# A change to a kernel

A Trainium2 kernel in raw Bass. Each change is traced through the code before it is run; then its result is given, and at the end why.

## The inputs

The reference program's inputs, by name, type and shape:

~~~text
x: float32 [2, 256, 512]
ctx_1024: float32 [2, 512, 128]
mask_SxS2_ff0: float32 [256, 512]
L0_attn_q_weight: float32 [512, 512]
L0_attn_q_scale: float32 [512]
L0_attn_k_weight: float32 [128, 512]
L0_attn_k_scale: float32 [128]
L0_attn_v_weight: float32 [128, 512]
L0_attn_v_scale: float32 [128]
L0_attn_o_weight: float32 [512, 512]
L0_attn_o_scale: float32 [512]
L0_ffn_qweight: int32 [8, 512, 16]
L0_ffn_lut4: float32 [512, 16]
L0_ffn_lut8: float32 [512, 256]
L0_ffn_bias: float32 [512]
~~~

## The kernel

This version passes the check below. Parts that the changes do not touch are left out, as marked.

~~~python
# ... lines 1 to 3 stand in the diff
F32 = mybir.dt.float32
BF16 = mybir.dt.bfloat16
I32 = mybir.dt.int32
U8 = mybir.dt.uint8
ALU = mybir.AluOpType
ACT = mybir.ActivationFunctionType
AX = mybir.AxisListType
P = 128
B, S, D = 2, 256, 512
T2 = 512
H, G, HD = 32, 8, 16
R = H // G
N = B * S
NT = N // P
DT = D // P
QT = S // P
KV = G * HD
VW = 32
Q_PART = (0, 0, 1, 1, 0, 2)
K_PART = (0, 1, 0, 1, 2, 0)
SLOTS = len(Q_PART)
KR = SLOTS * HD
MX_PARTS = 3
KRM = KR + MX_PARTS
MX_ROWS = MX_PARTS * R
HT = P // HD
EPS = 1e-5
LOWEST = -3.4e38
HUGE = 1e6
SAFE = 1e30
LUT = 16
# ... lines 35 to 38 left out
WORDS = D // BITS
UNITS = 2 * B * G
SM_RING = 3
# ... lines 42 to 61 stand in the diff
def batch(u):
    return u // G % B
def group(u):
    return u % G
def key_tiles(u):
    return (T2 if layer(u) else S) // P
def first_chunk(u):
    return sum(key_tiles(v) for v in range(u))
def fills(u):
    return R * QT if layer(u) else R
# ... lines 72 to 74 left out
    return sum(fills(v) for v in range(u))
def head_rows(g):
    return slice(g * R % HT, g * R % HT + R)
def upcoming(u):
    if u + SCORES_AHEAD < L1:
        return [(u + SCORES_AHEAD, i) for i in range(fills(u + SCORES_AHEAD))]
# ... lines 81 to 86 stand in the diff
        held = []
        for n in range(LUT // 2):
            place, after = (-1, 0) if n == 0 else free_at.pop(0)
            fills_.append((o, n, place, after))
            steps.append(("leaf", o, n, place))
            held.append((0, place))
            while len(held) > 1 and held[-1][0] == held[-2][0]:
                level, source = held.pop()
                into = held.pop()[1]
                merges += 1
                steps.append(("merge", o, level + 1, into, source))
                free_at.append((source, merges))
# ... lines 99 to 120 stand in the diff
    def side_at(c, what, t):
        SIDE[c].append((what, t))
    for b in range(B):
        for n, t in enumerate(range(b * QT, (b + 1) * QT)):
# ... lines 125 to 131 stand in the diff
            side_at(at + (5 + 2 * n) * late, "turn_x2", t)
            side_at(at + (16 + 2 * n) * late, "ffn", t)
    SIDE[first_chunk(UNITS)].sort(key=lambda s: ("norm_x2", "turn_x2", "ffn").index(s[0]))
    for o in range(DT):
# ... lines 136 to 142 stand in the diff
        def sb(name, shape, dt=F32):
            return stack.enter_context(nc.sbuf_tensor(name, shape, dt))
        def sem(name):
            return stack.enter_context(nc.semaphore(name))
        ident = sb("ident", [P, P])
        ones = sb("ones", [P, P])
# ... lines 149 to 151 left out
        woT = sb("woT", [P, DT, D])
        x = sb("x", [P, NT, D])
        O = sb("O", [P, NT, D])
        QA = sb("QA", [P, B, HT, DT, S], BF16)
        KA1 = sb("KA1", [P, G, N], BF16)
        KA2 = sb("KA2", [P, G, B * T2], BF16)
        V1 = sb("V1", [P, NT, G, VW])
        V2 = sb("V2", [P, B * T2 // P, G, VW])
        SM = sb("SM", [P, SM_RING, R * QT, T2])
        PTs = sb("PTs", [P, PT_RING, R * S])
        maskq = sb("maskq", [P, QT, T2])
        mx = sb("mx", [P, MX_RING, R * QT])
        mx_left = sb("mx_left", [P, R * QT])
        rsum = sb("rsum", [P, QT, R, 1])
        masks = sb("masks", [P, DT, PLANES, WORDS, 8], I32)
# ... lines 167 to 179 stand in the diff
        limit = sb("limit", [P, 4])
        guard_tmp = sb("guard_tmp", [P, 2, P])
# ... lines 182 to 191 left out
        wo_raw = free(1, 0, DT * D).rearrange("p (i o) -> p i o", i=DT)
# ... lines 193 to 195 left out
        kf = free(2, 2 * T2, N)
        abs_o = SM[:, 2, DT + 1:DT + 1 + D // S, 0:S]
# ... lines 198 to 204 stand in the diff
                   for flat in (O[:].rearrange("p t d -> p (t d)").bitcast(BF16), x[:].rearrange("p t d -> p (t d)").bitcast(BF16))]
        k_parts = V2[:].rearrange("p a g v -> p (a g v)").bitcast(BF16)[:, 0:3 * N].rearrange("p (s n) -> p s n", s=3)
        c_parts = free(0, 0, DT * D).bitcast(BF16)[:, 0:3 * B * T2].rearrange("p (s n) -> p s n", s=3)
        bit = masks[:].rearrange("p o c w b -> p o c (w b)").bitcast(U8).rearrange("p o c (w b k) -> p o c w k b", w=WORDS, k=4)
        OT = wkvT[:, 0, :]
        x2T = wkvT[:, 1:3, :].rearrange("p a (b n) -> p (a b) n", n=P)
# ... lines 211 to 229 stand in the diff
        ld_planes = sem("ld_planes")
        ld_x = sem("ld_x")
# ... lines 232 to 234 left out
        ld_wo = sem("ld_wo")
# ... lines 236 to 238 left out
        ld_lut = sem("ld_lut")
        const_ready = sem("const_ready")
        pool_own = sem("pool_own")
# ... lines 242 to 251 stand in the diff
        q_ready = sem("q_ready")
        q_out = sem("q_out")
        v_out = sem("v_out")
        q_split = sem("q_split")
        c_split = sem("c_split")
        v2_ready = sem("v2_ready")
# ... lines 258 to 264 stand in the diff
        a_full = sem("a_full")
        sm_ready = sem("sm_ready")
# ... lines 267 to 272 left out
        pm_free = sem("pm_free")
        ps_full = sem("ps_full")
        ps_free = sem("ps_free")
# ... lines 276 to 282 stand in the diff
        y_sent = sem("y_sent")
        block = stack.enter_context(nc.Block())
        def dma_tile(eng, dst, src, s):
            eng.dma_start(dst, src).then_inc(s, 16)
        @block.sync
        def _(sp):
# ... lines 289 to 299 left out
            def send_q(n):
                b, o0, o1 = Q_SENDS[n]
                sp.wait_ge(q_split, 2 + n)
                for s in range(SLOTS):
                    dma_tile(sp, QA[s * HD:(s + 1) * HD, b, :, o0:o1, :], q_parts[b][:, Q_PART[s], o0:o1, :], qa_ready[n])
            sp.wait_ge(q_split, 1)
# ... lines 306 to 308 left out
            sp.wait_ge(qa_ready[-1], 16 * SLOTS)
            dma_tile(sp, x[:], x_tok.rearrange("(t p) d -> p t d", p=P), ld_xn)
            sp.wait_ge(c_split, 1)
            send_k(KA2, c_parts, ka2_ready)
            sp.wait_ge(scales, 4)
            dma_tile(sp, maskq[:], mask.rearrange("(t p) k -> p t k", p=P), ld_mask)
            def rows_of_x1(b, o0, o1, ready):
# ... lines 316 to 322 stand in the diff
                rows_of_x1(b, EARLY * R * HD // P, DT, qa2_rest[b])
            for t in range(NT):
                sp.wait_ge(y_ready, t + 1)
                dma_tile(sp, out[t * P:(t + 1) * P, :], O[:, t, :], y_sent)
            sp.wait_ge(y_sent, 16 * NT)
        @block.gpsimd
        def _(pool):
            own = [0]
            def link(ins):
                own[0] += 1
                ins.then_inc(pool_own, 1)
                pool.wait_ge(pool_own, own[0])
            nc.gpsimd.memset(ones[:], 1.0)
            link(nc.gpsimd.memset(ident[:], 0.0))
            nc.gpsimd.affine_select(out=ident[:], in_=ident[:], compare_op=ALU.not_equal, fill=1.0, base=0,
                                    pattern=[[-1, P]], channel_multiplier=1).then_inc(const_ready, 1)
            link(nc.gpsimd.memset(V1[:], 0.0))
            nc.gpsimd.memset(V1[:, :, :, HD:HD + 1], 1.0).then_inc(const_ready, 1)
            pool.wait_ge(const_ready, 2)
            nc.gpsimd.memset(KA1[KR:KRM], -1.0).then_inc(const_ready, 1)
# ... lines 343 to 348 stand in the diff
                    pool.wait_ge(rows_full, u - 1)
                split_ = [mxb[:, u % 2, :, s * R:(s + 1) * R].rearrange("p q r -> p r q") for s in range(MX_PARTS)]
                whole = mx[:, u % MX_RING, :].rearrange("p (r q) -> p r q", q=QT)
                left = mx_left[:].rearrange("p (r q) -> p r q", q=QT)
                link(nc.gpsimd.tensor_copy(split_[0], whole))
# ... lines 354 to 364 stand in the diff
                link(nc.gpsimd.tensor_copy(c_parts[:, 0], cT))
                yield
# ... lines 367 to 370 left out
                nc.gpsimd.tensor_tensor(c_parts[:, 2], cT, c_parts[:, 1], ALU.subtract).then_inc(c_split, 1)
                yield
                pool.wait_ge(ka1_ready, 16 * SLOTS)
# ... lines 374 to 376 left out
                nc.gpsimd.tensor_copy(V2[:, :, :, 0:HD], cN.rearrange("p (t g d) -> p t g d", g=G, d=HD)).then_inc(v2_ready, 1)
                yield
                pool.wait_ge(signs, 3)
                pool.wait_ge(scales, 4)
# ... lines 381 to 397 stand in the diff
            def keep_x1(t):
                pool.wait_ge(x1_ready, t + 1)
                nc.gpsimd.tensor_copy(x[:, t].rearrange("p (o h d) -> p o h d", o=DT, d=HD), by_dim(O[:, t])).then_inc(x1_kept, 1)
# ... lines 401 to 407 left out
        def _(act):
            own = [0]
            def link(ins):
                own[0] += 1
                ins.then_inc(act_own, 1)
                act.wait_ge(act_own, own[0])
# ... lines 414 to 418 left out
            nc.scalar.activation(wkvT[:], wkv_raw, ACT.Sign).then_inc(signs, 1)
            act.wait_ge(ld_wq, 16)
            nc.scalar.activation(wqT[:], wq_raw, ACT.Sign).then_inc(signs, 1)
            act.wait_ge(scales, 1)
            act.wait_ge(q_ready, 1)
# ... lines 424 to 435 stand in the diff
                    act.wait_ge(pv_done, c - PT_RING + 1)
                for j in range(2):
                    act.wait_ge(t_full, 2 * c + j + 1)
                    nc.scalar.activation(PTs[:, c % PT_RING, j * 512:(j + 1) * 512], PT[:, (2 * c + j) % T_RING, :],
# ... lines 440 to 473 stand in the diff
                rows(u)
            for u in range(UNITS):
                for k in range(key_tiles(u)):
                    exps(u, k)
                    if k == 0 and u + ROWS_AHEAD < L1:
                        rows(u + ROWS_AHEAD)
                    if k == 0 and u >= 1:
# ... lines 481 to 487 stand in the diff
                side(what, t)
        @block.vector
        def _(dve):
            own = [0]
            def link(ins):
                own[0] += 1
                ins.then_inc(dve_own, 1)
                dve.wait_ge(dve_own, own[0])
            def step(ins):
                own[0] += 1
                ins.then_inc(dve_own, 1)
                value = own[0]
                yield
                dve.wait_ge(dve_own, value)
# ... lines 502 to 528 left out
                def step(ins):
                    guards[0] += 1
                    ins.then_inc(guarded, 1)
                    dve.wait_ge(guarded, guards[0])
# ... lines 533 to 583 left out
            def output_scales():
                dve.wait_ge(sums_ready, 3)
# ... lines 586 to 592 left out
            def weights():
                for n in range(Q_FIRST, len(Q_SENDS)):
                    yield from split_q(n)
                dve.wait_ge(ld_planes, 16)
# ... lines 597 to 611 stand in the diff
                        dve.wait_ge(merged, merges[0])
            merges = [0]
            def maxima(u, i):
                f = first_fill(u) + i
                dve.wait_ge(a_full, f + 1)
                if u >= MX_RING and i == 0:
                    dve.wait_ge(mx_split, min(u - MX_RING + 1, L1))
                if layer(u):
                    if u >= L1 + SM_RING:
# ... lines 621 to 637 stand in the diff
            def normalise(u):
                if u == 0:
                    for n in range(Q_FIRST):
                        dve.wait_ge(qa_ready[n], 16 * SLOTS)
                if u >= L1 and group(u) == 0:
                    dve.wait_ge(x1_kept, QT * (batch(u) + 1))
                dve.wait_ge(pm_full, u + 1)
                pm = PM[:, 0:QT * P].rearrange("p (q r v) -> p q r v", q=QT, r=R)
                ready = step(vec.reciprocal(rsum[:], pm[:, :, :, HD:HD + 1]))
                next(ready)
# ... lines 648 to 658 stand in the diff
                    ins = vec.bn_stats(stats[:, i], src[i])
                    if i == n - 1:
                        yield from step(ins)
                for i in range(n):
                    ins = vec.bn_aggr(mv[:, i], stats[:, i])
                yield from step(ins)
# ... lines 665 to 675 stand in the diff
                yield
                dve.wait_ge(ready, t + n)
            def side(what, t):
                if what == "project_o":
                    if t == 0:
                        dve.wait_ge(ld_xn, 16)
                    dve.wait_ge(ps_full, PS_USE[(what, t)] + 1)
                    guard(o_fits, HUGE, *columns(PS[:].rearrange("p (a n) -> p a n", a=1)))
                    vec.tensor_tensor(tmp[:], PS[:], x[:, t], ALU.add).then_inc(ps_free, 1)
# ... lines 685 to 708 stand in the diff
                        yield from layernorm(sums_, [x[:, t + i] for i in range(QT)], x2_ready, t)
                if what == "ffn":
                    dve.wait_ge(x2_ready, t + 1)
                    yield from step(vec.tensor_tensor(tmp[:], x[:, t], biasb[:], ALU.add))
                    dve.wait_ge(ps_full, PS_USE[(what, t)] + 1)
                    vec.tensor_tensor(tmp[:], tmp[:], ps_bank(what, t), ALU.add).then_inc(ps_free, 1)
                    yield
                    dve.wait_ge(ps_free, PS_USE[(what, t)] + 1)
# ... lines 717 to 728 left out
            for u in range(SCORES_AHEAD):
                for i in range(fills(u)):
# ... lines 731 to 741 stand in the diff
                        maxima(v, i)
                    now[0] = first_chunk(u) + k
# ... lines 744 to 757 left out
        def _(pe):
            mm = nc.tensor.matmul
            def sums(cols, total, n, ready):
                pe.wait_ge(abs_ready, ready)
                if n == 1:
                    last = mm(cols, total, ones[:, 0:1], start=True, stop=True)
                else:
                    last = mm(cols, ones[:], total, start=True, stop=True)
                return last
            pe.wait_ge(const_ready, 1)
# ... lines 768 to 770 left out
            pe.wait_ge(signs, 1)
            for i in range(DT):
                last = mm(PA[:, 0, :], wkvT[:, i, 0:KV], xT[:, i, :], start=(i == 0), stop=(i == DT - 1))
            last.then_inc(q_ready, 1)
            sums(PM[:, DT:DT + 1], abs_kv[:, 0:KV], 1, 1)
# ... lines 776 to 781 stand in the diff
                    last.then_inc(q_ready, 1)
            pe.wait_ge(signs, 2)
            project_q(0, range(1))
            pe.wait_ge(scales, 1)
            for o in range(DT):
                last = sums(PM[:, o:o + 1], abs_q[:, o * P:(o + 1) * P], 1, 2)
            mm(PM[:, B_COL:B_COL + 4], ones[:], bound[:, 0:4], start=True, stop=True).then_inc(sums_ready, 1)
# ... lines 789 to 793 left out
            last.then_inc(q_ready, 1)
            project_q(1, range(DT))
            def scores(u, i):
                f = first_fill(u) + i
                b, g = batch(u), group(u)
                if i == 0:
                    if layer(u):
                        pe.wait_ge(ka2_ready, 16 * SLOTS)
                    else:
                        pe.wait_ge(ka1_ready, 16 * SLOTS)
                        sends = [n for n, (sb_, o0, o1) in enumerate(Q_SENDS) if sb_ == b and o0 <= g * R * HD // P < o1]
                        pe.wait_ge(qa_ready[sends[0]], 16 * SLOTS)
                if layer(u) and g == 0 and i == 0:
# ... lines 807 to 822 stand in the diff
                pe.wait_ge(mx_split, u + 1)
                if u == 0:
# ... lines 825 to 833 stand in the diff
                n = 2 * c + j
                if n < T_RING:
                    pe.wait_ge(q_out, 1 + B * DT)
                else:
# ... lines 838 to 844 stand in the diff
                c = first_chunk(u) + k
                n = 2 * c + j
                pe.wait_ge(exp_done, n - T_RING + 1)
                for i in range(4 * j, 4 * j + 4):
                    if k == 0:
                        pe.wait_ge(sub_done, R * QT * (u - L1) + i // QT + (i % QT) * R + 1)
                    last = nc.tensor.transpose(PT[:, n % T_RING, (i % 4) * P:(i % 4 + 1) * P],
                                               SM[:, u % SM_RING, i, k * P:(k + 1) * P], ident[:])
                last.then_inc(t_full, 1)
            def product(u, k):
                c = first_chunk(u) + k
                pe.wait_ge(exp_done, 2 * c + 2)
# ... lines 857 to 863 stand in the diff
                for r in range(R):
                    last = mm(PO[VW * r:VW * (r + 1), 0:S], V[:, batch(u) * key_tiles(u) + k, group(u), :],
                              PTs[:, c % PT_RING, r * S:(r + 1) * S], start=(k == 0), stop=(k == key_tiles(u) - 1),
                              tile_position=(0, VW * r))
                last.then_inc(pv_done, 1)
# ... lines 869 to 878 left out
            def turn_unit(u):
# ... lines 880 to 882 left out
                else:
                    pe.wait_ge(pm_free, u)
                for q in range(QT):
                    last = nc.tensor.transpose(PM[:, q * P:(q + 1) * P], OT[:, q * P:(q + 1) * P], ident[:])
                last.then_inc(pm_full, 1)
            def side(what, t):
# ... lines 889 to 892 left out
                if what == "turn_o":
                    pe.wait_ge(pm_free, (t // QT + 1) * G)
                if what == "turn_x1":
                    pe.wait_ge(x1_ready, t + 1)
                if what == "turn_x2":
# ... lines 898 to 903 stand in the diff
                    pe.wait_ge(wo_scaled, DT)
                    pe.wait_ge(ps_free, PS_USE[("turn_o", t)] + 1)
                    for i in range(DT):
                        last = mm(PS[:], tile[:, i, :], woT[:, i, :], start=(i == 0), stop=(i == DT - 1))
                elif what == "ffn":
                    turned = ("turn_x2", t if t < NT - QT else NT - 1)
# ... lines 910 to 917 stand in the diff
            for i in range(fills(0)):
                scores(0, i)
# ... lines 920 to 928 stand in the diff
                    due = ahead[k * len(ahead) // key_tiles(u):(k + 1) * len(ahead) // key_tiles(u)]
                    for j in range(2):
                        if layer(u):
                            turn(u, k, j)
                        else:
# ... lines 934 to 952 stand in the diff
            warm(PT[:, 0], WARM[1])
            for what, t in SIDE[first_chunk(UNITS)]:
                side(what, t)
_OUT = ((B, S, D), "float32")
def kernel(**inputs):
# ... lines 958 to 977 left out
    for name, v in lay.items():
        v = np.ascontiguousarray(v)
        arrays[f"in_{name}"] = v
        args.append(nc.dram_tensor(f"in_{name}", v.shape, mybir.dt.from_np(v.dtype), kind="ExternalInput").ap())
# ... lines 982 to 985 left out
~~~

## The check

Each version is built for the chip and then run in the instruction-level simulator with its race detector on. The run must end, and the outputs must be finite and agree with the reference within bounds. A version can fail by a data race, a semaphore race, a deadlock, NaN or inf, wrong values, a read of memory that it has not written, or a refusal by the build. The simulator fills memory that was never written with NaN and refuses most reads of bytes that still belong to an earlier tile. The race detector takes semaphore waits and drains, with what follows from them, as order. Queue order serves between TensorE's matmuls and transposes, except in the row-tile case below; on another engine it does not order a compute instruction's write after an earlier compute instruction's read, whatever the distance. It also counts as data races, when nothing orders them, two engines on one PSUM bank and 32-partition quadrant, reads included; two matmuls from different row tiles of one tiling mode into one bank and quadrant; and two Pool instructions in which different Q7 cores both read or both write the same 16 partitions, the cores being counted from each operand's start partition. A wait on an engine's compute instruction covers its earlier compute instructions. Most reads of SBUF or PSUM bytes last written under another tensor's name are refused, padding included.

## Change 1, to the kernel above

~~~diff
--- before.py
+++ after.py
@@ -1,3 +1,4 @@
+import math
 from contextlib import ExitStack
 import concourse.bass as bass
 from concourse import mybir
@@ -42,20 +43,23 @@
 MX_RING = 4
 L1 = B * G
 X1_KEPT = {L1 + 9: 2, L1 + 10: 3}
-ROWS_AHEAD = 2
-SCORES_AHEAD = 3
+ROWS_AHEAD = 1
+SCORES_AHEAD = 2
 PT_RING = 3
-T_RING = 3
-Q_SENDS = ((0, 0, 1), (0, 1, 2), (0, 2, 4), (1, 0, 4))
+T_RING = 2
+A_RING = 3
+Q_SENDS = ((0, 0, 1), (0, 1, 2), (0, 2, 4), (1, 0, 2), (1, 2, 4))
 Q_FIRST = 3
-SPREAD = (((0, 2), (4, 6)), ((0, 3), (7, 10)))
+SPREAD = (((0, 2), (4, 7)), ((0, 3), (7, 10)))
 STEPS = (4, 3)
 MORE_STEPS = ((G + 1, (0, 0, 6, 0, 6, 0, 0, 0, 4, 0)),
               (2 * G + 1, (0, 0, 0, 9, 0, 0, 0, 0)),
               (3 * G + 1, (0, 0, 0, 0, 0, 0, 0, 0)))
-LAG = {"norm_x2": 0, "project_o": 1, "ffn": 1, "turn_x1": 1, "turn_o": 0, "turn_x2": 0, "turn_w": 0}
-Q_STEPS = 5
-AHEAD = 3
+LAG = {"norm_x2": 0, "project_o": 1, "ffn": 1, "turn_x1": 0, "second_x1": 0, "third_x1": 0, "turn_o": 0, "turn_x2": 0, "turn_w": 0}
+X1_PARTS = ("turn_x1", "second_x1", "third_x1")
+Q_STEPS = 13
+FIRST_LEAF = 7
+CLAMP = 2.0 ** 125
 WARM = (28, 28)
 def layer(u):
     return u // (B * G)
@@ -81,6 +85,13 @@
     if L1 <= u + 2 < UNITS:
         return [(u + 2, i) for i in range(fills(u + 2))]
     return []
+def root_scales():
+    scales_ = [1.0]
+    for _ in range(3):
+        scales_.append(-math.copysign((abs(scales_[-1]) / 2) ** (1 / 3), scales_[-1]))
+    return scales_[:0:-1]
+ROOT_SCALES = root_scales()
+ROOT_GUESS = 0x5EF9DFC0 - (1 << 31)
 def table_plan():
     steps, fills_, free_at, merges = [], [], [(i, 0) for i in range(LEAVES)], 0
     for o in range(DT):
@@ -99,22 +110,35 @@
                 held.append((level + 1, into))
     return steps, fills_
 def table_pace():
-    steps, _ = table_plan()
-    pace, left = {}, Q_STEPS + len(steps)
+    steps, leaves = table_plan()
+    merges = [n for n, step in enumerate(steps) if step[0] == "merge"]
+    slots = [(u, 0) for u in range(FIRST_LEAF, L1)] + [(u, k) for u in range(L1, UNITS) for k in (0, 2)]
+    slots = slots[:len(leaves)]
+    fill_pace = {first_chunk(u) + k: 1 for u, k in slots}
+    clamp_pace = {}
+    for u, k in slots:
+        at = (u + 2, R * QT - 1 if k else R * QT - 3)
+        clamp_pace[at] = clamp_pace.get(at, 0) + 1
+    pace, done, began = {}, -Q_STEPS, {}
     for u in range(UNITS):
         for k in range(key_tiles(u)):
+            c = first_chunk(u) + k
             busy = u in (G + 1, G + 2, G + 3) and k == 0 or layer(u) and k == 3
-            pace[first_chunk(u) + k] = n = min(left, 0 if busy else 1)
-            left -= n
-    assert left == 0
-    fill_pace, done, n = {}, -Q_STEPS, 0
-    kinds = [s[0] for s in steps]
-    for c in sorted(pace):
-        done += pace[c]
-        due = sum(k == "leaf" for k in kinds[:max(done + AHEAD, 0)])
-        fill_pace[c] = due - n
-        n = due
-    return pace, fill_pace
+            pace[c] = 0
+            if busy or done == len(merges):
+                continue
+            if done >= 0:
+                whole = sum(step[0] == "leaf" for step in steps[:merges[done]])
+                at, half = slots[whole - 1]
+                if (u, k) < (at + 1, 0) if not half else (u, k) < (at + 1, 1):
+                    continue
+                began[done + 1] = c
+            pace[c] = 1
+            done += 1
+    assert done == len(merges)
+    for (u, k), (_, _, _, freed) in zip(slots, leaves):
+        assert not freed or began[freed] < first_chunk(u) + k
+    return pace, fill_pace, clamp_pace
 def kernel_body(nc, x_tok, x_T, wq_T, wkv_T, wo_T, scales_in, v_scale, o_scale,
                 ctx, ctx_T, mask, qweight, lut4, bias, out):
     SIDE = {c: [] for c in range(first_chunk(UNITS) + 1)}
@@ -125,7 +149,8 @@
             at = first_chunk(G * (b + 1) + 1)
             side_at(at + SPREAD[b][0][n], "turn_o", t)
             side_at(at + SPREAD[b][0][n] + 1, "project_o", t)
-            side_at(at + SPREAD[b][1][n], "turn_x1", t)
+            for part, what in enumerate(X1_PARTS):
+                side_at(at + SPREAD[b][1][n] + part, what, t)
             at = first_chunk(B * G + G * (b + 1) + 1) if b < B - 1 else first_chunk(UNITS)
             late = b < B - 1
             side_at(at, "norm_x2", t)
@@ -136,7 +161,7 @@
         side_at(first_chunk(3 * G + 4) + o, "turn_w", o)
     EXTRA = {first_chunk(first) + n: count for first, counts in MORE_STEPS for n, count in enumerate(counts)}
     STEPS_LOW, FILLS_LOW = table_plan()
-    PACE, FILL_PACE = table_pace()
+    PACE, FILL_PACE, CLAMP_PACE = table_pace()
     order = [s for c in sorted(SIDE) for s in SIDE[c] if s[0] != "norm_x2"]
     PS_USE = {what: n for n, what in enumerate(order)}
     with ExitStack() as stack:
@@ -167,13 +192,18 @@
         leaf = sb("leaf", [P, LEAVES - DT, D])
         lut = sb("lut", [P, DT, LUT])
         vo_scales = maskq[:].rearrange("p q t -> p (q t)")[:, 0:KV + D]
+        clamp_high = sb("clamp_high", [P, DT, LUT // 2])
+        clamp_low = sb("clamp_low", [P, DT, LUT // 2])
+        clamp_scale = sb("clamp_scale", [P, DT, LUT // 2])
+        clamp_bias = sb("clamp_bias", [P, DT, LUT // 2])
         planes = sb("planes", [P, DT, PLANES, WORDS], I32)
         scl = sb("scl", [P, DT + 1])
         wsum = sb("wsum", [P, DT + 1])
         biasb = sb("biasb", [P, D])
         oT = sb("oT", [P, DT, P])
-        xq = sb("xq", [P, 2, DT, P])
+        tmp2 = sb("tmp2", [P, D])
         parts = sb("parts", [P, 3, DT, S], BF16)
+        minus = sb("minus", [P, P], BF16)
         tmp = sb("tmp", [P, D])
         bound = sb("bound", [P, 4])
         fits = sb("fits", [P, 2], I32)
@@ -198,7 +228,6 @@
         sv = free(2, 3 * T2, KV)
         identb = free(2, 3 * T2 + KV, P // 2).bitcast(BF16)
         mxb = free(2, 3 * T2 + KV + P // 2, QT * P).bitcast(BF16).rearrange("p (a q n) -> p a q n", a=2, q=QT)
-        mx_rows = SM[0:MX_ROWS, 2, DT, 0:S].bitcast(BF16).rearrange("p (a n) -> p a n", a=2)
         so = tmp[:]
         B_COL = 8
         q_parts = [flat[:, 0:3 * DT * S].rearrange("p (s o n) -> p s o n", s=3, o=DT)
@@ -211,19 +240,22 @@
         w_low = xT
         def place(n, o):
             return w_low[:, o] if n < 0 else wqT[:, n] if n < DT else leaf[:, n - DT]
+        def x1_part(what, t):
+            return parts[:, X1_PARTS.index(what), :, t % QT * P:(t % QT + 1) * P]
         def by_dim(row):
             return row.rearrange("p (o d h) -> p o h d", o=DT, d=HD)
         def inputs(row):
             return row.rearrange("p (w k b) -> p w k b", w=WORDS, k=4)
         w_lowT = wqT
         PT = stack.enter_context(nc.psum_tensor("PT", [P, T_RING, 512], F32))
-        PA = stack.enter_context(nc.psum_tensor("PA", [P, 2, 512], F32))
+        PA = stack.enter_context(nc.psum_tensor("PA", [P, A_RING, 512], F32))
         PO = stack.enter_context(nc.psum_tensor("PO", [P, 512], F32))
+        maxima_rows = [PO[VW * j:VW * j + MX_PARTS, S:2 * S].bitcast(BF16).rearrange("p (r n) -> p r n", r=2) for j in range(2)]
         PM = stack.enter_context(nc.psum_tensor("PM", [P, 512], F32))
         PS = stack.enter_context(nc.psum_tensor("PS", [P, 512], F32))
         def q_psum(b, o):
-            bank = 2 * b + o // 2
-            return (PS[:] if bank == 3 else PT[:, bank, :])[:, (o % 2) * S:(o % 2 + 1) * S]
+            bank = PS[:] if (b, o // 2) == (1, 0) else PT[:, 0 if b else o // 2, :]
+            return bank[:, (o % 2) * S:(o % 2 + 1) * S]
         LAST_BANKS = {("turn_x2", NT - 1): PA[:, 0], ("ffn", NT - 2): PA[:, 1], ("ffn", NT - 1): PT[:, 0]}
         def ps_bank(what, t):
             return LAST_BANKS.get((what, t), PS[:])
@@ -242,10 +274,14 @@
         dve_own = sem("dve_own")
         guarded = sem("guarded")
         act_own = sem("act_own")
-        leaf_filled = sem("leaf_filled")
+        masks_ready = sem("masks_ready")
+        clamps = sem("clamps")
+        leaf_signed = sem("leaf_signed")
+        leaf_ready = sem("leaf_ready")
         merged = sem("merged")
         signs = sem("signs")
         abs_ready = sem("abs_ready")
+        wo_sums = sem("wo_sums")
         sums_ready = sem("sums_ready")
         scales = sem("scales")
         wo_scaled = sem("wo_scaled")
@@ -258,7 +294,6 @@
         mx_split = sem("mx_split")
         rows_full = sem("rows_full")
         rows_out = sem("rows_out")
-        rows_in = [sem(f"rows_in{i}") for i in range(2)]
         qa_ready = [sem(f"qa_ready{n}") for n in range(len(Q_SENDS))]
         ka1_ready = sem("ka1_ready")
         ka2_ready = sem("ka2_ready")
@@ -276,7 +311,6 @@
         x1_ready = sem("x1_ready")
         x1_kept = sem("x1_kept")
         x2_ready = sem("x2_ready")
-        x1_split = sem("x1_split")
         qa2_first = [sem(f"qa2_first{b}") for b in range(B)]
         qa2_rest = [sem(f"qa2_rest{b}") for b in range(B)]
         y_ready = sem("y_ready")
@@ -316,7 +350,7 @@
                 for s in range(SLOTS):
                     dma_tile(sp, QA[s * HD:(s + 1) * HD, b, :, o0:o1, :], parts[:, Q_PART[s], o0:o1, :], ready)
             for b in range(B):
-                sp.wait_ge(x1_split, QT * (b + 1))
+                sp.wait_ge(ps_free, PS_USE[(X1_PARTS[-1], QT * (b + 1) - 1)] + 1)
                 sp.wait_ge(a_full, first_fill(G * (b + 1)))
                 sp.wait_ge(t_full, 2 * first_chunk(G * (b + 1)))
                 rows_of_x1(b, 0, EARLY * R * HD // P, qa2_first[b])
@@ -343,6 +377,7 @@
             pool.wait_ge(const_ready, 3)
             link(nc.gpsimd.memset(mxb, 0.0))
             nc.gpsimd.tensor_copy(identb, ident[:]).then_inc(const_ready, 1)
+            nc.gpsimd.tensor_scalar(minus[:], ident[:], -(HD ** 0.5), None, ALU.mult).then_inc(const_ready, 1)
             def split_maxima(u):
                 pool.wait_ge(sm_ready, first_fill(u + 1))
                 if u >= 2:
@@ -354,11 +389,13 @@
                 link(nc.gpsimd.tensor_tensor(left, whole, split_[0], ALU.subtract))
                 link(nc.gpsimd.tensor_copy(split_[1], left))
                 nc.gpsimd.tensor_tensor(split_[2], left, split_[1], ALU.subtract).then_inc(mx_split, 1)
-            def send_maxima(u):
-                pool.wait_ge(rows_out, u + 1)
-                b, g = batch(u), group(u)
-                dma_tile(pool, QA[KR:KRM, b, head_rows(g), g * R // HT, :], mx_rows[:, u % 2, :], rows_in[u % 2])
             def split_context():
+                pool.wait_ge(signs, 4)
+                link(nc.gpsimd.tensor_tensor(wo_raw[:, 0:2], wo_raw[:, 0:2], wo_raw[:, 2:4], ALU.add))
+                yield
+                nc.gpsimd.tensor_tensor(abs_o, wo_raw[:, 0].rearrange("p (a o) -> p a o", o=S),
+                                        wo_raw[:, 1].rearrange("p (a o) -> p a o", o=S), ALU.add).then_inc(wo_sums, 1)
+                yield
                 pool.wait_ge(ld_ctx, 32)
                 pool.wait_ge(abs_ready, 2)
                 pool.wait_ge(signs, 2)
@@ -381,17 +418,29 @@
                 for i in range(DT):
                     nc.gpsimd.tensor_tensor(woT[:, i, :], woT[:, i, :], so, ALU.mult).then_inc(wo_scaled, 1)
                     yield
+            def clamp(o, n, where):
+                clamped[0] += 1
+                pool.wait_ge(leaf_signed, clamped[0])
+                row = place(where, o)
+                nc.gpsimd.tensor_scalar(row, row, clamp_high[:, o, n:n + 1], clamp_low[:, o, n:n + 1],
+                                        ALU.min, ALU.max).then_inc(leaf_ready, 1)
+            clamped = [0]
+            leaves_left = iter(FILLS_LOW)
             def shift(u):
                 for i in range(R * QT):
                     pool.wait_ge(sm_ready, first_fill(u) + i + 1)
                     n = row_block(u, i)
                     row = SM[:, u % SM_RING, n, :]
                     nc.gpsimd.tensor_scalar(row, row, -1.0, mx[:, u % MX_RING, n:n + 1], ALU.mult, ALU.add).then_inc(sub_done, 1)
+                    for _ in range(CLAMP_PACE.get((u, i), 0)):
+                        clamp(*next(leaves_left)[:3])
             between = split_context()
             for u in range(L1):
                 split_maxima(u)
-                send_maxima(u)
-                if u >= 1:
+                for i in range(R * QT):
+                    for _ in range(CLAMP_PACE.get((u, i), 0)):
+                        clamp(*next(leaves_left)[:3])
+                for _ in range(2 * (1 <= u <= 4 or 7 <= u <= 8)):
                     next(between, None)
             for _ in between:
                 pass
@@ -424,12 +473,14 @@
             nc.scalar.activation(kf, PA[:, 0, :], ACT.Copy, scale=wsum[:, 4:5]).then_inc(q_out, 1)
             act.wait_ge(scales, 2)
             for b in range(B):
+                if b == 1:
+                    act.wait_ge(ld_wo, 16)
+                    link(nc.scalar.activation(woT[:], wo_raw, ACT.Sign))
+                    nc.scalar.activation(wo_raw, wo_raw, ACT.Abs).then_inc(signs, 2)
                 for o in range(DT):
                     act.wait_ge(q_ready, 2 + b * (DT + 1) + (o | 1))
                     nc.scalar.activation(qf[b][:, o], q_psum(b, o), ACT.Copy,
                                          scale=wsum[:, o:o + 1]).then_inc(q_out, 1)
-            act.wait_ge(ld_wo, 16)
-            nc.scalar.activation(woT[:], wo_raw, ACT.Sign).then_inc(signs, 1)
             def exps(u, k):
                 c = first_chunk(u) + k
                 if c >= PT_RING:
@@ -440,34 +491,39 @@
                                          ACT.Exp, scale=-1.0 if layer(u) else 1.0).then_inc(exp_done, 1)
             def rows(u):
                 act.wait_ge(rows_full, u + 1)
-                if u >= 2:
-                    act.wait_ge(rows_in[u % 2], 16 * (u // 2))
-                nc.scalar.activation(mx_rows[:, u % 2, :], PO[0:MX_ROWS, S:2 * S], ACT.Copy).then_inc(rows_out, 1)
+                b, g = batch(u), group(u)
+                heads = head_rows(g)
+                for j in range(2):
+                    nc.scalar.activation(QA[KR:KRM, b, heads.start + 2 * j:heads.start + 2 * j + 2, g * R // HT, :], maxima_rows[j],
+                                         ACT.Copy).then_inc(rows_out, 1)
             def unload(u):
                 act.wait_ge(pv_done, first_chunk(u + 1))
                 if u >= 1:
                     act.wait_ge(pm_full, u)
                 nc.scalar.activation(OT, PO[:, 0:S], ACT.Copy).then_inc(po_free, 1)
             def side(what, t):
-                if what not in ("turn_o", "turn_x1", "turn_x2", "turn_w"):
+                if what not in ("turn_o", "turn_x2", "turn_w") + X1_PARTS:
                     return
                 act.wait_ge(ps_full, PS_USE[(what, t)] + 1)
                 turned = ps_bank(what, t).rearrange("p (o n) -> p o n", o=DT)
                 if what in ("turn_o", "turn_x2"):
                     nc.scalar.activation(oT2[t % 2], turned, ACT.Copy).then_inc(ps_free, 1)
-                if what == "turn_x1":
-                    if t >= 2:
-                        act.wait_ge(x1_split, t - 1)
-                    nc.scalar.activation(xq[:, t % 2], turned, ACT.Copy, scale=HD ** -0.5).then_inc(ps_free, 1)
+                if what in X1_PARTS:
+                    if what == "turn_x1" and t >= QT:
+                        act.wait_ge(qa2_first[t // QT - 1], 16 * SLOTS)
+                        act.wait_ge(qa2_rest[t // QT - 1], 16 * SLOTS)
+                    nc.scalar.activation(x1_part(what, t), turned, ACT.Copy, scale=HD ** -0.5).then_inc(ps_free, 1)
                 if what == "turn_w":
                     nc.scalar.activation(w_lowT[:, :, t * P:(t + 1) * P], turned, ACT.Copy).then_inc(ps_free, 1)
             def fill(o, n, where, merges_before):
                 if where < 0 and o == 0:
-                    act.wait_ge(ld_lut, 32)
+                    act.wait_ge(clamps, 1)
+                    act.wait_ge(masks_ready, 1)
                     act.wait_ge(q_ready, 2 + B * DT)
                 if merges_before:
                     act.wait_ge(merged, merges_before)
-                nc.scalar.activation(place(where, o), lut[:, o, 2 * n:2 * n + 1].broadcast_to([P, D]), ACT.Copy).then_inc(leaf_filled, 1)
+                nc.scalar.activation(inputs(place(where, o)), bit[:, o, 0], ACT.Identity, scale=clamp_scale[:, o, n:n + 1],
+                                     bias=clamp_bias[:, o, n:n + 1]).then_inc(leaf_signed, 1)
             oT2 = (oT[:], x2T)
             fills_left = iter(FILLS_LOW)
             for u in range(ROWS_AHEAD):
@@ -481,7 +537,7 @@
                         unload(u - 1)
                     for what, t in SIDE[first_chunk(u) + k]:
                         side(what, t)
-                    for _ in range(FILL_PACE[first_chunk(u) + k]):
+                    for _ in range(FILL_PACE.get(first_chunk(u) + k, 0)):
                         fill(*next(fills_left))
             unload(UNITS - 1)
             for what, t in SIDE[first_chunk(UNITS)]:
@@ -597,15 +653,27 @@
                 for b in range(8):
                     ins = vec.tensor_scalar(masks[:, :, :, :, b], planes[:], b, 0x01010101,
                                             ALU.logical_shift_right, ALU.bitwise_and)
-                yield from step(ins)
+                    if b == 7:
+                        ins.then_inc(masks_ready, 1)
+                    if b % 2:
+                        yield
+                dve.wait_ge(masks_ready, 1)
+                dve.wait_ge(ld_lut, 32)
+                pairs = lut[:].rearrange("p o (n k) -> p o n k", k=2)
+                even, odd = pairs[:, :, :, 0], pairs[:, :, :, 1]
+                vec.tensor_tensor(clamp_high[:], even, odd, ALU.max)
+                vec.tensor_tensor(clamp_low[:], even, odd, ALU.min)
+                link(vec.tensor_tensor(clamp_bias[:], odd, even, ALU.is_ge))
+                link(vec.tensor_scalar(clamp_bias[:], clamp_bias[:], -2.0 * CLAMP, CLAMP, ALU.mult, ALU.add))
+                vec.tensor_scalar(clamp_scale[:], clamp_bias[:], -2.0, None, ALU.mult).then_inc(clamps, 1)
+                yield
+                dve.wait_ge(clamps, 1)
                 leaves = 0
                 for kind, o, n, into, *source in STEPS_LOW:
                     if kind == "leaf":
                         leaves += 1
-                        dve.wait_ge(leaf_filled, leaves)
-                        ins = vec.copy_predicated(inputs(place(into, o)), bit[:, o, 0], inputs(lut[:, o, 2 * n + 1:2 * n + 2].broadcast_to([P, D])))
-                        yield from step(ins)
                     else:
+                        dve.wait_ge(leaf_ready, leaves)
                         vec.copy_predicated(inputs(place(into, o)), bit[:, o, n], inputs(place(source[0], o))).then_inc(merged, 1)
                         merges[0] += 1
                         yield
@@ -621,17 +689,17 @@
                         dve.wait_ge(t_full, 2 * first_chunk(u - SM_RING + 1))
                     if u == L1 and i == 0:
                         dve.wait_ge(ld_mask, 16)
-                        dve.wait_ge(signs, 3)
+                        dve.wait_ge(wo_sums, 1)
                         dve.wait_ge(ka2_ready, 16 * SLOTS)
                         dve.wait_ge(v2_ready, 1)
-                        dve.wait_ge(rows_in[0], 16 * L1 // 2)
-                        dve.wait_ge(rows_in[1], 16 * L1 // 2)
+                    if u == L1 + 1 and i == 0:
+                        dve.wait_ge(rows_full, L1)
                     n = row_block(u, i)
-                    vec.tensor_tensor_reduce(SM[:, u % SM_RING, n, :], PA[:, f % 2, :], maskq[:, n % QT, :], 1.0, LOWEST,
+                    vec.tensor_tensor_reduce(SM[:, u % SM_RING, n, :], PA[:, f % A_RING, :], maskq[:, n % QT, :], 1.0, LOWEST,
                                              ALU.add, ALU.max, mx[:, u % MX_RING, n:n + 1]).then_inc(sm_ready, 1)
                     tick()
                 else:
-                    vec.tensor_reduce(mx[:, u % MX_RING, QT * i:QT * (i + 1)], PA[:, f % 2, :].rearrange("p (q k) -> p q k", q=QT),
+                    vec.tensor_reduce(mx[:, u % MX_RING, QT * i:QT * (i + 1)], PA[:, f % A_RING, :].rearrange("p (q k) -> p q k", q=QT),
                                       AX.X, ALU.max).then_inc(sm_ready, 1)
                     tick()
                     tick()
@@ -648,11 +716,9 @@
                 tick()
                 next(ready, None)
                 t = batch(u) * QT
-                for q in range(QT):
-                    ins = vec.tensor_tensor(
-                        O[:, t + q, group(u) * R * HD:(group(u) + 1) * R * HD].rearrange("p (r d) -> p r d", r=R),
-                        pm[:, q, :, 0:HD], rsum[:, q].broadcast_to([P, R, HD]), ALU.mult)
-                ins.then_inc(pm_free, 1)
+                vec.tensor_tensor(
+                    O[:, t:t + QT, group(u) * R * HD:(group(u) + 1) * R * HD].rearrange("p q (r d) -> p q r d", r=R),
+                    pm[:, :, :, 0:HD], rsum[:].broadcast_to([P, QT, R, HD]), ALU.mult).then_inc(pm_free, 1)
             def layernorm(src, dst, ready, t):
                 n = len(src)
                 for i in range(n):
@@ -665,11 +731,14 @@
                 v, y, guess, t1 = var[:, 0:n], root[:, 0, 0:n], root[:, 1, 0:n], root[:, 2, 0:n]
                 yield from step(vec.tensor_scalar(v, mv[:, 0:n, 1], EPS, None, ALU.add))
                 yield from step(vec.tensor_scalar(guess.bitcast(I32), v.bitcast(I32), 1, None, ALU.logical_shift_right))
-                yield from step(vec.tensor_scalar(y.bitcast(I32), guess.bitcast(I32), -1.0, float(0x5F3759DF), ALU.mult, ALU.add))
-                for _ in range(3):
-                    yield from step(vec.scalar_tensor_tensor(out=t1, in0=y, scalar=-0.5, in1=y, op0=ALU.mult, op1=ALU.mult))
-                    yield from step(vec.tensor_tensor(t1, t1, v, ALU.mult))
-                    yield from step(vec.scalar_tensor_tensor(out=y, in0=t1, scalar=1.5, in1=y, op0=ALU.add, op1=ALU.mult))
+                yield from step(vec.tensor_scalar(y.bitcast(I32), guess.bitcast(I32), -1.0, float(ROOT_GUESS), ALU.mult, ALU.add))
+                for scaled in ROOT_SCALES:
+                    if n == 1:
+                        yield from step(vec.scalar_tensor_tensor(out=t1, in0=y, scalar=v, in1=y, op0=ALU.mult, op1=ALU.mult))
+                    else:
+                        yield from step(vec.tensor_tensor(t1, y, v, ALU.mult))
+                        yield from step(vec.tensor_tensor(t1, t1, y, ALU.mult))
+                    yield from step(vec.scalar_tensor_tensor(out=y, in0=t1, scalar=-3.0 * scaled ** 2, in1=y, op0=ALU.add, op1=ALU.mult))
                 for i in range(n):
                     given = src[i] if len(dst[i].shape) == 2 else src[i].rearrange("p (o h d) -> p o h d", o=DT, d=HD)
                     vec.tensor_scalar(dst[i], given, mv[:, i, 0:1], y[:, i:i + 1], ALU.subtract, ALU.mult).then_inc(ready, 1)
@@ -685,24 +754,13 @@
                     yield
                     dve.wait_ge(ps_free, PS_USE[(what, t)] + 1)
                     yield from layernorm([tmp[:]], [by_dim(O[:, t])], x1_ready, t)
-                if what == "turn_x1":
-                    dve.wait_ge(ps_free, PS_USE[(what, t)] + 1)
-                    if t >= QT:
-                        dve.wait_ge(qa2_first[t // QT - 1], 16 * SLOTS)
-                        dve.wait_ge(qa2_rest[t // QT - 1], 16 * SLOTS)
-                    src = xq[:, t % 2]
-                    piece = [parts[:, s, :, t % QT * P:(t % QT + 1) * P] for s in range(3)]
-                    yield from step(vec.tensor_copy(piece[0], src))
-                    yield from step(vec.tensor_tensor(src, src, piece[0], ALU.subtract))
-                    yield from step(vec.tensor_copy(piece[1], src))
-                    yield vec.tensor_tensor(piece[2], src, piece[1], ALU.subtract).then_inc(x1_split, 1)
                 if what == "norm_x2":
                     dve.wait_ge(pm_free, B * G + (t // QT + 1) * G)
                     if t < NT - QT:
                         yield from step(vec.tensor_tensor(tmp[:], O[:, t], x[:, t], ALU.add))
                         yield from layernorm([tmp[:]], [x[:, t]], x2_ready, t)
                     elif t == NT - QT:
-                        sums_ = [tmp[:], xq[:, 0].rearrange("p o n -> p (o n)")]
+                        sums_ = [tmp[:], tmp2[:]]
                         for i in range(QT):
                             ins = vec.tensor_tensor(sums_[i], O[:, t + i], x[:, t + i], ALU.add)
                         yield from step(ins)
@@ -731,11 +789,7 @@
                     maxima(u, i)
             for u in range(UNITS):
                 ahead = upcoming(u)
-                if u == 1:
-                    dve.wait_ge(ld_wo, 16)
-                    vec.tensor_reduce(abs_o, wo_raw.rearrange("p i (a o) -> p a o i", o=S), AX.X, ALU.add,
-                                      apply_absolute_value=True).then_inc(abs_ready, 1)
-                if u == 3:
+                if u == 4:
                     output_scales()
                 for k in range(key_tiles(u)):
                     for v, i in ahead[k * len(ahead) // key_tiles(u):(k + 1) * len(ahead) // key_tiles(u)]:
@@ -776,6 +830,8 @@
             sums(PM[:, P:P + KV], abs_kv[:, KV:2 * KV], KV, 1).then_inc(sums_ready, 1)
             def project_q(b, tiles):
                 for o in tiles:
+                    if (b, o) == (1, 2):
+                        pe.wait_ge(q_out, 1 + 2)
                     for i in range(DT):
                         last = mm(q_psum(b, o), wqT[:, i, o * P:(o + 1) * P], xT[:, i, b * S:(b + 1) * S],
                                   start=(i == 0), stop=(i == DT - 1))
@@ -807,16 +863,16 @@
                     pe.wait_ge(qa2_first[b], 16 * SLOTS)
                 if layer(u) and g == EARLY and i == 0:
                     pe.wait_ge(qa2_rest[b], 16 * SLOTS)
-                if f >= 2:
-                    pe.wait_ge(sm_ready, f - 1)
+                if f >= A_RING:
+                    pe.wait_ge(sm_ready, f - A_RING + 1)
                 elif f == 0:
                     pe.wait_ge(q_out, 1)
                 if layer(u):
                     h, q = g * R + row_block(u, i) // QT, row_block(u, i) % QT
-                    last = mm(PA[:, f % 2, :], QA[0:KR, b, h % HT, h // HT, q * P:(q + 1) * P], KA2[0:KR, g, b * T2:(b + 1) * T2], start=True, stop=True)
+                    last = mm(PA[:, f % A_RING, :], QA[0:KR, b, h % HT, h // HT, q * P:(q + 1) * P], KA2[0:KR, g, b * T2:(b + 1) * T2], start=True, stop=True)
                 else:
                     for q in range(QT):
-                        last = mm(PA[:, f % 2, q * S:(q + 1) * S], QA[0:KR, b, (g * R + i) % HT, g * R // HT, q * P:(q + 1) * P],
+                        last = mm(PA[:, f % A_RING, q * S:(q + 1) * S], QA[0:KR, b, (g * R + i) % HT, g * R // HT, q * P:(q + 1) * P],
                                   KA1[0:KR, g, b * S:(b + 1) * S], start=True, stop=True)
                 last.then_inc(a_full, 1)
             def turn_maxima(u):
@@ -825,9 +881,12 @@
                     pe.wait_ge(v_out, NT)
                     pe.wait_ge(const_ready, 4)
                 else:
-                    pe.wait_ge(rows_out, u)
-                for q in range(QT):
-                    last = mm(PO[:, S + q * P:S + (q + 1) * P], mxb[:, u % 2, q, :], identb, start=True, stop=True)
+                    pe.wait_ge(rows_out, 2 * u)
+                for r in range(R):
+                    for q in range(QT):
+                        last = nc.tensor.transpose(maxima_rows[r // 2][:, r % 2, q * P:(q + 1) * P],
+                                                   mxb[:, u % 2, q, r:r + (MX_PARTS - 1) * R + 1:R], identb,
+                                                   tile_position=(0, VW * (r // 2)))
                 last.then_inc(rows_full, 1)
             def direct(u, k, j):
                 c = first_chunk(u) + k
@@ -838,7 +897,7 @@
                     pe.wait_ge(exp_done, n - T_RING + 1)
                 b, g = batch(u), group(u)
                 if k == 0 and j == 0:
-                    pe.wait_ge(rows_in[u % 2], 16 * (u // 2 + 1))
+                    pe.wait_ge(rows_out, 2 * (u + 1))
                 mm(PT[:, n % T_RING, :], KA1[0:KRM, g, b * S + k * P:b * S + (k + 1) * P],
                    QA[0:KRM, b, g * R % HT + 2 * j:g * R % HT + 2 * j + 2, g * R // HT, :], start=True, stop=True).then_inc(t_full, 1)
             def turn(u, k, j):
@@ -857,7 +916,7 @@
                 if k == 0 and u >= 1:
                     pe.wait_ge(po_free, u)
                 if k == 0 and u < L1:
-                    pe.wait_ge(rows_out, min(u + ROWS_AHEAD + 1, L1))
+                    pe.wait_ge(rows_out, 2 * min(u + ROWS_AHEAD + 1, L1))
                 V = V2 if layer(u) else V1
                 if u == B * G and k == 0:
                     pe.wait_ge(v2_ready, 1)
@@ -898,6 +957,8 @@
                     pe.wait_ge(x2_ready, t + 1)
                 if what == "turn_w":
                     pe.wait_ge(merged, (LUT // 2 - 1) * DT)
+                if what in X1_PARTS[1:]:
+                    pe.wait_ge(const_ready, 5)
                 ps_claim(what, t, n)
                 bank = ps_bank(what, t)
                 if what == "project_o":
@@ -910,8 +971,15 @@
                     pe.wait_ge(ps_free, max(PS_USE[turned], PS_USE[("turn_w", DT - 1)]) + 1)
                     for i in range(DT):
                         last = mm(bank, tile[:, i, :], w_lowT[:, i, :], start=(i == 0), stop=(i == DT - 1))
+                elif what in X1_PARTS[1:]:
+                    last = mm(bank.rearrange("p (o n) -> p o n", o=DT), minus[:], x1_part(X1_PARTS[X1_PARTS.index(what) - 1], t),
+                              start=False, stop=True, skip_group_check=True)
+                elif what == "turn_x1":
+                    for i in range(DT):
+                        last = mm(bank[:, i * P:(i + 1) * P], O[:, t, i * P:(i + 1) * P], ident[:],
+                                  start=(i == 0), stop=(i == DT - 1), is_transpose=True)
                 else:
-                    src = {"turn_o": O, "turn_x1": O, "turn_x2": x, "turn_w": w_low}[what]
+                    src = {"turn_o": O, "turn_x2": x, "turn_w": w_low}[what]
                     for i in range(DT):
                         last = nc.tensor.transpose(bank[:, i * P:(i + 1) * P], src[:, t, i * P:(i + 1) * P], ident[:])
                 last.then_inc(ps_full, 1)
@@ -920,9 +988,6 @@
             for i in range(fills(1)):
                 scores(1, i)
             turn_maxima(0)
-            for i in range(fills(2)):
-                scores(2, i)
-            turn_maxima(1)
             for u in range(UNITS):
                 ahead = upcoming(u)
                 for k in range(key_tiles(u)):
@@ -934,19 +999,23 @@
                             direct(u, k, j)
                         for v, i in due[j * len(due) // 2:(j + 1) * len(due) // 2]:
                             scores(v, i)
-                    if k >= 1:
+                    if k % 2 == 0 and k >= 2:
+                        product(u, k - 2)
                         product(u, k - 1)
-                    elif u >= 1:
+                    elif k == 0 and u >= 1:
+                        product(u - 1, key_tiles(u - 1) - 2)
                         product(u - 1, key_tiles(u - 1) - 1)
                     if k == 0 and u + ROWS_AHEAD < L1:
                         turn_maxima(u + ROWS_AHEAD)
-                    if u == 2 and k == 0:
+                    if u == 3 and k == 0:
                         pe.wait_ge(q_out, 1 + B * DT)
-                        sums(PS[:], abs_o, D, 3).then_inc(sums_ready, 1)
+                        pe.wait_ge(wo_sums, 1)
+                        mm(PS[:], ones[:], abs_o, start=True, stop=True).then_inc(sums_ready, 1)
                     if k == 1 and u >= 1:
                         turn_unit(u - 1)
                     for what, t in SIDE[first_chunk(u) + k]:
                         side(what, t)
+            product(UNITS - 1, key_tiles(UNITS - 1) - 2)
             product(UNITS - 1, key_tiles(UNITS - 1) - 1)
             turn_unit(UNITS - 1)
             pe.wait_ge(exp_done, 2 * first_chunk(UNITS))
~~~

### Trace

Step 1, inventory of the diff in order.
- Constants: `ROWS_AHEAD` 1, `SCORES_AHEAD` 2, `T_RING` 2, new `A_RING` 3, `Q_SENDS` of five entries (batch 1 now in two), `SPREAD`, `X1_PARTS`, `Q_STEPS`, `CLAMP`.
- `root_scales`, a new `table_pace` with `CLAMP_PACE`, three x1 side stages.
- New SBUF tensors `clamp_*`, `tmp2`, `minus`; `xq` and `mx_rows` go.
- PSUM: `PT` two banks, `PA` three, `maxima_rows` a bf16 view of `PO`, and a new `q_psum`.
- Semaphores `masks_ready`, `clamps`, `leaf_signed`, `leaf_ready`, `wo_sums` come; `leaf_filled`, `rows_in`, `x1_split` go.
- Sync: `rows_of_x1` gated by `ps_free`.
- Pool: `minus`, sums of `wo_raw`, `clamp`; `send_maxima` goes.
- Scalar: sign and abs of wo moved, `rows` writes `QA`, x1 parts, leaf fills.
- Vector: clamp setup, a merged `normalise` product, the layernorm root, x1 work removed.
- Tensor: ring indices, `turn_maxima` as transposes, x1 accumulation, product pairs.

Step 2, PSUM count and `q_psum`. Banks: 2 + 3 + 1 + 1 + 1 = 8. Batch 0 uses PT0 for o = 0, 1 and PT1 for o = 2, 3; batch 1 uses PS, then PT0. Does batch 1, o = 2 overwrite PT0 while Scalar still reads it? `if (b, o) == (1, 2): pe.wait_ge(q_out, 1 + 2)` covers `kf` plus both batch 0 reads. The first `direct` waits `1 + B * DT` = 9. Closed.

Step 3, `PO`. `turn_maxima` writes 3 partitions at 0 or 32. The slice `r:r+9:4` gives columns r, r+4, r+8, which are the three parts of head r. A 2-byte transpose clears the bank's bits in its quadrants (the Trainium skill, PSUM page), so an open product group would lose its sum. At unit u, k = 0 the queue holds both products of u-1, then `turn_maxima(u + 1)`; `product(u, 0)` comes a unit later, so no group is open. Runs of 128 elements are even and 4-byte aligned. Scalar order is `rows(u+1)`, which waits `rows_full`, then `unload(u-1)`, so that read follows the transposes; `product(u, 0)` waits `po_free` and `2 * min(u + ROWS_AHEAD + 1, L1)`. Nothing collides here.

Step 4, deadlock over `PT_RING` 3 and pairs of products. Chunk 3 needs `pv_done` 1, given at u = 1, k = 0. In layer 1, `exps(u, 3)` needs `product(u, 0)`, issued at k = 2; `exps(u+1, 0)` needs `product(u, 1)`, also at k = 2; `exps(u+1, 1)` needs `product(u, 2)`, issued at u+1, k = 0. Of Scalar's exps, `turn(u, k, 0)` needs only the previous chunk's first. The chain advances.

Step 5, x1 parts. Transposes with `start=(i == 0)` set bits in the bank, then `start=False` adds `minus` times the bf16 part: -4 times a part scaled by 1/4 leaves the residue. Could another side take PS between? Batch 0 has offsets 0, 1, 2, 3, then 4 to 6 and 7 to 9; batch 1 has 0, 1, 3, 4, then 7 to 12. None falls between. `const_ready` 5 is the `minus` write. Reuse of `parts` waits both `qa2` semaphores.

Step 6, five sends. The first three read `q_parts[0]`, which lies in `O`; n = 3 is (1, 0, 2) and n = 4 is (1, 2, 4), both reading `q_parts[1]`, which lies in `x`:
`dma_tile(sp, QA[s * HD:(s + 1) * HD, b, :, o0:o1, :], q_parts[b][:, Q_PART[s], o0:o1, :], qa_ready[n])`.
Each n has its own semaphore, raised to 16 * 6 = 96. Who protects these sources before reuse? For `O`, `normalise(0)` waits `qa_ready[n]` for every n below `Q_FIRST` = 3. For `x`, the printed lines are
`sp.wait_ge(qa_ready[-1], 16 * SLOTS)` then
`dma_tile(sp, x[:], x_tok.rearrange(...), ld_xn)`.
Before the change `qa_ready[-1]` was n = 3, the only batch 1 send. Now it is n = 4. The six transfers of n = 3 still read part of the bytes that the load of all of `x[:]` overwrites.

Step 7, can another wait supply the order? `send_q(4)` waits `q_split` 6, a Vector count, which says that the splitting is done and not that send 3 has read. `qa_ready[3]` is waited by the tensor queue in `scores` at u = 8, and nothing printed returns that to the sync queue before the load. Three lines after `sp.wait_ge(q_split, 1)` are left out, as is `split_q`; they are unchanged, and what they hold is not guessed. Issue order on sync does not help: the Trainium skill's DMA page says completion is not FIFO per issuing engine and that nothing orders DMAs across the 16 engines. The same page does say that, within one queue of one engine, a later completion implies earlier reads are over, so on silicon the reads may well be safe; the checker, however, takes semaphore waits and drains as order. The read of `x` by send 3 against the write by the `ld_xn` load is therefore unordered.

Step 8, remaining places. For wo, Scalar's `signs` goes 2 to 4 and Pool waits 4; `abs_o` is the sum of four tiles, and the matmul waits `wo_sums`. Scalar now waits `ld_wo` before batch 1's q copies; where that load is issued is left out.

Clamps: with odd ≥ even the bias is -C and the scale 2C, so bit 1 gives C, clamped to the larger entry; correct. `clamps` is raised before any fill, and merges wait `leaf_ready`.

SM slot 2 is first overwritten at u = 17, after `rows_full` 16; slot 1 at u = 16 waits `wo_sums`. Pool's wait for `scales` 4 needs the tensor queue at u = 3, which needs only `split_maxima(4)`. No second fault appears.

Step 9, weighing. One finding stands: splitting batch 1's send leaves `qa_ready[3]` unwaited before `x` is reloaded, an unordered DMA read and DMA write on every schedule that the printed lines allow. What could save it is an unseen wait or a detector that credits queue order to DMAs. The forecast is a data race on `x`.

Verdict before the run: it fails with a data race (chance of passing: 25 in 100).

### Result

The version deadlocked.

~~~text
DeadlockException: Deadlock detected!
simulate(): machine quiescent with 18 timeline(s) still parked — deadlock:
  core 0 I-1331: parked on SemWait { wait: SyncWait { sync_type: semaphore, id: 151, ant_name: Some("ps_full"), wait_mode: sem_ge_imm, wait_value: Some(23), wait_reg: None }, receive_overhead_ns: 8 }
  core 0 I-144: parked on SemWait { wait: SyncWait { sync_type: semaphore, id: 160, ant_name: Some("y_ready"), wait_mode: sem_ge_imm, wait_value: Some(1), wait_reg: None }, receive_overhead_ns: 0 }
  core 0 I-2980: parked on SemWait { wait: SyncWait { sync_type: semaphore, id: 142, ant_name: Some("a_full"), wait_mode: sem_ge_imm, wait_value: Some(179), wait_reg: None }, receive_overhead_ns: 11 }
  core 0 I-5343: parked on SemWait { wait: SyncWait { sync_type: semaphore, id: 119, ant_name: Some("merged"), wait_mode: sem_ge_imm, wait_value: Some(28), wait_reg: None }, receive_overhead_ns: 12 }
  core 0 I-639: parked on SemWait { wait: SyncWait { sync_type: semaphore, id: 143, ant_name: Some("sm_ready"), wait_mode: sem_ge_imm, wait_value: Some(179), wait_reg: None }, receive_overhead_ns: 35 }
[cut]
~~~

## Trying a fix

The cut message shows `merged` 28, `ps_full` 23, `a_full` 179 and `sm_ready` 179. Only `turn_w` on the tensor queue waits for 28, in chunk (28, 0). There are 32 leaves; the new `slots` put the last at (27, 0), and three merges follow it. `table_pace` gives each chunk one merge: (28, 0), (28, 1), (28, 2). In (28, 1) Vector first runs `maxima(30, 2)`: 64 + 14 * 8 + 2 + 1 = 179. Its `scores` stand behind the parked `turn_w`. Scalar's 23 is that `turn_w`; Pool's `sm_ready` 179 is `shift(30)`. So the new pace outran the unchanged `turn_w` schedule. The wait must stand at (28, 2) or later, yet before `ffn` 0 in (29, 0). Moving `ffn` into units without `maxima` is riskier, so all four turns go to (28, 3).

~~~diff
--- before.py
+++ after.py
@@ -159,5 +159,5 @@
     SIDE[first_chunk(UNITS)].sort(key=lambda s: ("norm_x2", "turn_x2", "ffn").index(s[0]))
     for o in range(DT):
-        side_at(first_chunk(3 * G + 4) + o, "turn_w", o)
+        side_at(first_chunk(3 * G + 4) + 3, "turn_w", o)
     EXTRA = {first_chunk(first) + n: count for first, counts in MORE_STEPS for n, count in enumerate(counts)}
     STEPS_LOW, FILLS_LOW = table_plan()
~~~

At (28, 3) the tensor queue has issued every `scores` of unit 30, so Vector can reach all three last merges, and `PS_USE` keeps its order. Four turns now share one chunk and take turns over PS with Scalar, whose exps there need only work already issued. The risks are Vector's left-out pacing lines, the left-out `ps_claim`, and a fault in the last units that the deadlock hid. A pass is more likely than not. Chance of passing: 77 in 100.

The patched version passed the check.

The run confirms that waiting for 28 merges at (28, 3) ends the deadlock; it was not made on a chip. Vector was parked on `a_full` 179 before the last merge, and the parked wait for 28 is that of `turn_w`. The patch cures the fault and keeps the new pace. It gives up the spread of the four turns over four chunks. "The wait must stand at (28, 2) or later" holds only for this pace: a pace that ended the merges earlier would move that bound. Moving two turns to (28, 2) was not tried.

## Why change 1 failed

The rule comes from the code: each queue stops at its wait, so a wait for a whole count may stand only where everything that the producer needs first from the same queue has been issued.

Before the change the pace protected `turn_w`: 5 + 60 steps, one per non-busy chunk, end at (27, 2), before unit 28 begins.

A chip would hang too: the Trainium skill's page on debugging hangs names unsatisfiable semaphore waits as a cause.

The trace in hindsight. No step ran `table_pace`; step 1 lists it, and step 4's "The chain advances" covered only the `PT`, `PTs` and product rings. Step 8's "No second fault appears" checked that merges wait `leaf_ready`, without asking when the last merge comes relative to the unchanged `pe.wait_ge(merged, (LUT // 2 - 1) * DT)`. The `slots` line and the chunk of `turn_w` were both printed.

Steps 6, 7 and 9 took the split `Q_SENDS` for an unordered write of `x`. No run reported such a race, and the patched version keeps both the five sends and `qa_ready[-1]`. "On every schedule" was therefore too strong. What orders the two in the checker no message shows; for the chip, step 7 itself noted that a later completion within one engine's queue implies earlier reads are over.

To carry over. When a change re-paces work spread over loop slots, compute the slot of the last item and compare it with the chunk where another in-order queue waits for the whole count, including what that queue must still issue before the producer can go on.
